# A change to a kernel

A Trainium2 kernel in raw Bass. Each change is traced through the code before it is run; then its result is given, and at the end why.

## The inputs

From the reference program:

~~~python
kernel_name = 'mk_seq_postln_d2_jaxref_r8_b38f14'
~~~

The reference program's inputs, by name, type and shape:

~~~text
L0_attn_x: float32 [1, 2048, 128]
L0_attn_w_qkv: float32 [3072, 128]
L0_attn_w_out: float32 [128, 1024]
L0_ffn_W1: float32 [128, 512]
L0_ffn_b1: float32 [512]
L0_ffn_W2: float32 [512, 128]
L0_ffn_b2: float32 [128]
L1_attn_dn_g: float32 [128]
L1_attn_dn_b: float32 [128]
L1_attn_gates_w: float32 [128, 384]
L1_attn_gates_b: float32 [384]
L1_attn_lr_w: float32 [128, 1]
L1_attn_lr_b: float32 [1]
L1_attn_out_w: float32 [128, 128]
L1_attn_out_b: float32 [128]
L1_attn_mn_g: float32 [128]
L1_attn_mn_b: float32 [128]
L1_attn_w1: float32 [128, 128]
L1_attn_b1: float32 [128]
L1_attn_w2: float32 [128, 128]
L1_attn_b2: float32 [128]
L1_ffn_routing_token: float32 [128]
L1_ffn_gamma_l: float32 [128]
L1_ffn_w1_l: float32 [64, 128]
L1_ffn_b1_l: float32 [64]
L1_ffn_w2_l: float32 [128, 64]
L1_ffn_b2_l: float32 [128]
L1_ffn_gamma_h: float32 [128]
L1_ffn_w1_h: float32 [512, 128]
L1_ffn_b1_h: float32 [512]
L1_ffn_w2_h: float32 [128, 512]
L1_ffn_b2_h: float32 [128]
~~~

## The kernel

This version passes the check below. Parts that the changes do not touch are left out, as marked.

~~~python
from contextlib import ExitStack
import numpy as np
import concourse.bass as bass
from concourse import mybir
F32 = mybir.dt.float32
BF16 = mybir.dt.bfloat16
I32 = mybir.dt.int32
ALU = mybir.AluOpType
ACT = mybir.ActivationFunctionType
AX_X = mybir.AxisListType.X
P = 128
def static(v):
    return isinstance(v, int)
def wait(eng, sem, value):
    if static(value) and value <= 0:
        return
    eng.wait_ge(sem, value)
def rope_tables(tokens, dim):
    half = dim // 2
    inv = (1.0 / 10000.0 ** (np.arange(0, dim, 2, dtype=np.float32) / np.float32(dim))).astype(np.float32)
    angle = np.outer(np.arange(tokens, dtype=np.float32), inv).astype(np.float32)
    cos, sin = np.cos(angle).T, np.sin(angle).T
    return (np.concatenate([cos] * 4).astype(np.float32),
            np.concatenate([-sin, sin, -sin, sin]).astype(np.float32))
def band_masks(window, blocked):
    q, k = np.arange(P)[:, None], np.arange(P)[None, :]
    own = (k <= q) & (q - k <= window)
    before = (q < window) & (k >= P - window) & (q - (k - P) <= window)
    out = np.stack([np.where(own, 0.0, blocked), np.where(own | before, 0.0, blocked)])
    return out.transpose(1, 0, 2).copy()
def level_masks(size, levels):
    i, j = np.arange(P)[:, None], np.arange(P)[None, :]
    out = []
    for _ in range(levels):
        out.append((i // (2 * size) == j // (2 * size)) & (i // size < j // size))
        size *= 2
    return np.stack(out).astype(np.float32).transpose(1, 0, 2).copy()
def build(nc, x, w_q, w_q_swapped, w_k, w_k_swapped, w_v, w_o, late_weights, row_vectors, kv_bias, out, late):
    T, C = x.shape
    INNER = w_v.shape[1]
    D = 64
    WINDOW = 32
    H = INNER // D
    NB = T // P
    G = 4
    GH = H // G
    PAIRS = GH // 2
    KEEP = P - WINDOW
    SCALE = float(D) ** -0.5
    BLOCKED = -1e9
    NCH = INNER // P
    UNITS = NB * G
    TG = T // 512
    GB = NB // TG
    NF = (late["b_f1"][1] - late["b_f1"][0])
    NHF = (late["b_h1"][1] - late["b_h1"][0])
    LF = late["w_l1"][1] - late["w_l1"][0]
    KVW = 2 * C + 1
    SUB = 16
    NSUB = P // SUB
    NLEV = 3
    HEAVY = 128
    EFFECTIVE = HEAVY * 9.0 / 8.0
    DESCENT = 50
    REBASE = (12, 24, 36)
    CAP = 80.0
    EPS = 1e-5
    assert SUB << NLEV == P and GB * TG == NB and NSUB * NB == P
    cos_np, sin_np = rope_tables(T, D)
    cos_dram = nc.inline_tensor(cos_np, name="rope_cos").ap()
    sin_dram = nc.inline_tensor(sin_np, name="rope_sin").ap()
    mask_np = band_masks(WINDOW, BLOCKED).astype(mybir.dt.np(BF16))
    mask_dram = nc.inline_tensor(mask_np, name="band_masks").ap()
    ident_dram = nc.inline_tensor(np.eye(P, dtype=np.float32), name="identity_f").ap()
    level_dram = nc.inline_tensor(level_masks(SUB, NLEV), name="level_masks").ap()
    before_dram = nc.inline_tensor(np.triu(np.ones((P, P), np.float32), 1), name="tokens_before").ap()
    with ExitStack() as ctx:
        scope = [ctx]
        def sb(name, shape, dt=F32):
            return scope[0].enter_context(nc.sbuf_tensor(name, shape, dt))
        def bank(name):
            return ctx.enter_context(nc.psum_tensor(name, [P, 512], F32))
        def sem(name):
            return ctx.enter_context(nc.semaphore(name))
        ident = sb("ident", [P, P])
        expo = sb("expo", [P, NB])
# ... lines 87 to 89 left out
        W = {n: late_sb[:, a:b] for n, (a, b) in late.items() if n != "end"}
# ... lines 91 to 94 left out
        before = sb("before", [P, P])
        first = ExitStack()
        scope[0] = first
        x_sb = sb("x_sb", [P, NB, C])
        ident_bf = sb("ident_bf", [P, P], BF16)
        masks = sb("masks", [P, 2, P], BF16)
        cos = sb("cos", [P, T])
        sin = sb("sin", [P, T])
        wq = sb("wq", [P, INNER])
        wqs = sb("wqs", [P, INNER])
        wk = sb("wk", [P, INNER])
        wks = sb("wks", [P, INNER])
        wv = sb("wv", [P, INNER])
        wo = sb("wo", [P, NCH, C])
        xn = sb("xn", [P, NB, C])
        xnT = sb("xnT", [P, T])
        xv = sb("xv", [P, P])
        stat = sb("stat", [P, NB])
        mean2 = sb("mean2", [P, NB])
        rms = sb("rms", [P, NB])
        junk = sb("junk", [P, C])
        t_cos = sb("t_cos", [P, 2, 4, P])
        t_sin = sb("t_sin", [P, 2, 4, P])
        qk = sb("qk", [P, G, 4, P])
        k_tail = sb("k_tail", [P, G, PAIRS, WINDOW])
        k_diff = sb("k_diff", [P, G, PAIRS, WINDOW])
        negmax = sb("negmax", [P, 2, 2, PAIRS])
        total = sb("total", [P, 2, 2, PAIRS])
        inv_total = sb("inv_total", [P, 2, 2, PAIRS])
# ... lines 124 to 131 left out
        XA = sb("XA", [P, NB, C])
        XB = sb("XB", [P, NB, C])
        XC = sb("XC", [P, NB, C])
        XD = sb("XD", [P, NB, C])
        XE = sb("XE", [P, NB, C])
# ... lines 137 to 154 left out
        BT = sb("BT", [P, NLEV, NB, P])
# ... lines 156 to 198 left out
        sel = sb("sel", [P, NB])
        score = sb("score", [P, NB])
        blocks_out = nc.dram_tensor("blocks_out", [NSUB, NB, SUB, SUB], F32).ap()
        blocks_in = nc.dram_tensor("blocks_in", [NSUB, NB, SUB, SUB], F32).ap()
        S_banks = ctx.enter_context(nc.psum_tensor("S", [P, 2, 4, P], F32))
        S = S_banks[:, :, 0:PAIRS, :]
        QK, QKS = bank("QK"), bank("QKS")
        PT = bank("PT")
        V_bank, Y_bank = bank("V"), bank("Y")
        V_ps, Y_ps = V_bank[:, 0:GH * D], Y_bank[:, 0:C]
        O_ps = bank("O")
        B = [S_banks[:, 0].rearrange("p a k -> p (a k)"), S_banks[:, 1].rearrange("p a k -> p (a k)"),
             QK[:], QKS[:], PT[:], V_bank[:], Y_bank[:], O_ps[:]]
        ld_x = sem("ld_x")
        ld_w = sem("ld_w")
        ld_t = sem("ld_t")
        stored = sem("stored")
        dve_step = sem("dve_step")
        pool_step = sem("pool_step")
        act_step = sem("act_step")
        sumsq_done = sem("sumsq_done")
        rms_done = sem("rms_done")
        xn_done = sem("xn_done")
        xt_done = sem("xt_done")
        xnT_done = sem("xnT_done")
# ... lines 224 to 232 left out
        mul_done = sem("mul_done")
        rope_done = sem("rope_done")
# ... lines 235 to 247 left out
        scaled_done = sem("scaled_done")
        sum_done = sem("sum_done")
# ... lines 250 to 347 left out
        kset = sem("kset")
        pool_sum = sem("pool_sum")
        dstart = sem("dstart")
        block = ctx.enter_context(nc.Block())
        @block.sync
        def _(sp):
            for h in range(2):
                sp.dma_start(x_sb[:, 8 * h:8 * h + 8, :],
                             x[1024 * h:1024 * h + 1024, :].rearrange("(n p) c -> p n c", p=P)).then_inc(ld_x, 16)
            sp.dma_start(ident[:], ident_dram).then_inc(ld_x, 16)
            sp.dma_start(masks[:], mask_dram).then_inc(ld_x, 16)
            for dst, src in ((wq, w_q), (wqs, w_q_swapped), (wk, w_k), (wks, w_k_swapped), (wv, w_v)):
                sp.dma_start(dst[:], src).then_inc(ld_w, 16)
            sp.dma_start(wo[:], w_o.rearrange("(n p) c -> p n c", p=P)).then_inc(ld_w, 16)
            for h in range(2):
                cols = slice(h * T // 2, (h + 1) * T // 2)
                sp.dma_start(cos[:, cols], cos_dram[:, cols]).then_inc(ld_t, 16)
                sp.dma_start(sin[:, cols], sin_dram[:, cols]).then_inc(ld_t, 16)
            sp.dma_start(late_sb[:], late_weights).then_inc(ld_late, 16)
            sp.dma_start(rows[:].rearrange("p a c -> p (a c)"), row_vectors.unsqueeze(0).broadcast_to([P, 6 * C])).then_inc(ld_late, 16)
            sp.dma_start(kv_b[:], kv_bias.unsqueeze(0).broadcast_to([P, KVW])).then_inc(ld_late, 16)
            sp.dma_start(lmask[:], level_dram).then_inc(ld_late, 16)
            sp.dma_start(before[:], before_dram).then_inc(ld_late, 16)
            sp.wait_ge(gram_done, TG)
            for j in range(NSUB):
                r = slice(SUB * j, SUB * j + SUB)
                sp.dma_start(blocks_out[j].rearrange("n r k -> r n k"), gram[r, :, r]).then_inc(blocks_kept, 16)
            sp.wait_ge(blocks_kept, 16 * NSUB)
            sp.dma_start(l16[:], blocks_out.rearrange("j n r k -> (j n) r k")).then_inc(l16_done, 16)
            sp.wait_ge(x16_done, 1)
            sp.dma_start(blocks_in.rearrange("j n k r -> (j n) k r"), x16[:]).then_inc(inverses_kept, 16)
            sp.wait_ge(inverses_kept, 16)
            sp.wait_ge(zeroed, 1)
            for j in range(NSUB):
                r = slice(SUB * j, SUB * j + SUB)
                sp.dma_start(invT[r, :, r], blocks_in[j].rearrange("n k r -> k n r")).then_inc(invT_ld, 16)
            out_v = out.rearrange("(n p) c -> p n c", p=P)
            for q in range(TG):
                sp.wait_ge(out_ready, q + 1)
                sp.dma_start(out_v[:, GB * q:GB * q + GB], XA[:, GB * q:GB * q + GB]).then_inc(stored, 16)
            sp.wait_ge(stored, 16 * TG)
        @block.tensor
        def _(pe):
            def project_qk(n, g, tok):
                wait(pe, mul_done, n)
                for j, (a, b) in enumerate(((wq, wqs), (wk, wks))):
                    for pr in range(PAIRS):
                        f = slice((PAIRS * g + pr) * P, (PAIRS * g + pr + 1) * P)
                        c = slice((PAIRS * j + pr) * P, (PAIRS * j + pr + 1) * P)
                        nc.tensor.matmul(QK[:, c], a[:, f], xnT[:, tok], start=True, stop=True)
                        last = nc.tensor.matmul(QKS[:, c], b[:, f], xnT[:, tok], start=True, stop=True)
                last.then_inc(qk_ps, 1)
            def project_v(n, g, b):
                pe.wait_ge(xv_done, b + 1)
                wait(pe, v_own_done, n)
                nc.tensor.matmul(V_ps, xv[:], wv[:, g * GH * D:(g + 1) * GH * D], start=True,
                                 stop=True).then_inc(v_ps, 1)
            def scores(u, g, variant):
                s = S
                pe.wait_ge(rope_done, u + 1)
                wait(pe, exp_done, u)
                for e in range(2):
# ... lines 410 to 422 left out
            def transpose_probs(u, g):
                pe.wait_ge(norm_done, u + 1)
                wait(pe, probsT_done, u)
                for h in range(GH):
                    last = nc.tensor.transpose(PT[:, h * P:(h + 1) * P], probs[:, g % 2, h % 2, h // 2, :], ident[:])
                last.then_inc(probsT_ps, 1)
            def attend(u, g):
                pe.wait_ge(probsT_done, u + 1)
                pe.wait_ge(v_mix_done, u + 1)
                wait(pe, oT_done, u)
                for h in range(GH):
                    r = slice(D * (h % 2), D * (h % 2) + D)
                    c = (h // 2) * P
                    nc.tensor.matmul(O_ps[r, c + WINDOW:c + P], v_own[:, g, h, :],
                                     probsT[:, g % 2, h, WINDOW:P], start=True, stop=True)
                    last = nc.tensor.matmul(O_ps[r, c:c + WINDOW], v_mix[:, g, h, :],
                                            probsT[:, g % 2, h, 0:WINDOW], start=True, stop=True)
                last.then_inc(o_ps, 1)
            def project_out(b):
                pe.wait_ge(oT_done, G * b + G)
                wait(pe, r1_done, b)
                for n in range(NCH):
                    last = nc.tensor.matmul(Y_ps, oT[:, n, :], wo[:, n, :], start=(n == 0), stop=(n == NCH - 1))
                last.then_inc(y_ps, 1)
            def u_par(g):
                return g % 2
            def steps(b):
                fixed = static(b)
                for g in range(G):
                    u = b * G + g
                    if not fixed or b < NB:
                        scores(u, g, 0 if fixed and b == 0 else 1)
                    if not fixed or b < NB - 1:
                        project_qk(u + G, g, bass.ts(b + 1, P))
                    if not fixed or 1 <= u <= UNITS:
                        transpose_probs(u - 1, (g - 1) % G)
                    if g == 2 and (not fixed or b >= 1):
                        project_out(b - 1)
                    if not fixed or 2 <= u <= UNITS + 1:
                        attend(u - 2, (g - 2) % G)
                    if not fixed or u + 2 < UNITS:
                        project_v(u + 2, (g + 2) % G, b + (g + 2) // G)
            pe.wait_ge(ld_x, 64)
            for n in range(NB):
                pe.wait_ge(xn_done, n + 1)
                nc.tensor.transpose((QK if n % 8 < 4 else QKS)[:, (n % 4) * P:(n % 4 + 1) * P], xn[:, n, :],
                                    ident[:]).then_inc(xt_done, 1)
                if n == 7:
                    pe.wait_ge(xnT_done, 2)
            pe.wait_ge(xnT_done, 4)
            pe.wait_ge(ld_w, 96)
            pe.wait_ge(scaled_done, 1)
            for g in range(G):
                project_qk(g, g, slice(0, P))
            for g in range(2):
                project_v(g, g, 0)
            pe.wait_ge(cast_done, 1)
            steps(0)
            steps(1)
            with pe.Fori(2, NB - 1) as b:
                steps(b)
            steps(NB - 1)
            steps(NB)
            tok = lambda n: slice(n * P, (n + 1) * P)
            grp = lambda q: slice(q * 512, (q + 1) * 512)
            def to_channels(stage, q, src, arrived, count):
                t = stage * TG + q
                pe.wait_ge(arrived, count)
                wait(pe, tr_done, t - 1)
                for i in range(GB):
                    last = nc.tensor.transpose(B[t % 2][:, tok(i)], src(GB * q + i), ident[:])
                last.then_inc(tr_ps, 1)
            pe.wait_ge(ld_late, 80)
            def hidden1(q):
                pe.wait_ge(tr_done, q + 1)
                for j in range(NF):
                    n = NF * q + j
                    wait(pe, hid_done, n - 3)
                    nc.tensor.matmul(B[2 + j], W["w_f1"][:, tok(j)], hT[:, grp(q)], start=True,
                                     stop=True).then_inc(hid_ps, 1)
            def out1(q):
                pe.wait_ge(hid_done, NF * (q + 1))
                wait(pe, r2_done, q - 1)
                for i in range(GB):
                    for j in range(NF):
                        last = nc.tensor.matmul(B[6 + q % 2][:, tok(i)], hid[:, j, tok(GB * q + i)],
                                                W["w_f2"][:, tok(j)], start=(j == 0), stop=(j == NF - 1))
                last.then_inc(y2_ps, 1)
# ... lines 511 to 631 left out
            for q in range(TG):
# ... lines 633 to 635 left out
                for j in range(NHF):
                    n = NHF * q + j
                    wait(pe, h1_done, n - 1)
                    nc.tensor.matmul(B[3 + n % 2], W["w_h1"][:, tok(j)], hT[:, grp(q)], start=True, stop=True).then_inc(h1_ps, 1)
            for q in range(TG):
                pe.wait_ge(l1_done, q + 1)
# ... lines 642 to 654 left out
            pe.wait_ge(kset, 2)
            nc.tensor.transpose(B[6][0:2, 0:P], ends[:], ident[:]).then_inc(redT_ps, 1)
            pe.wait_ge(redm_done, 2)
            nc.tensor.matmul(B[6][:, 0:2], ones[0:2, :], ends_d[:], start=True, stop=True).then_inc(ends_ps, 1)
# ... lines 659 to 671 left out
        def _(dve):
            count = [0]
            def chained(ins):
                count[0] += 1
                ins.then_inc(dve_step, 1)
                dve.wait_ge(dve_step, count[0])
            def rope_products(n, g, tok):
                dve.wait_ge(qk_ps, n + 1)
                wait(dve, rope_done, n - 1)
                b = g % 2
                nc.vector.tensor_tensor(t_cos[:, b], QK[:].rearrange("p (j t) -> p j t", j=4),
                                        cos[:, tok].unsqueeze(1).broadcast_to([P, 4, P]), ALU.mult)
                nc.vector.tensor_tensor(t_sin[:, b], QKS[:].rearrange("p (j t) -> p j t", j=4),
                                        sin[:, tok].unsqueeze(1).broadcast_to([P, 4, P]),
                                        ALU.mult).then_inc(mul_done, 1)
            def row_max(u, g):
                dve.wait_ge(scores_done, u + 1)
                nc.vector.tensor_reduce(negmax[:, g % 2], S, AX_X,
                                        ALU.max, negate=True).then_inc(max_done, 1)
            def normalise(u, g):
                dve.wait_ge(exp_done, u + 1)
                nc.vector.reciprocal(inv_total[:, g % 2], total[:, g % 2]).then_inc(inv_done, 1)
                dve.wait_ge(inv_done, u + 1)
                nc.vector.tensor_tensor(probs[:, g % 2], probs[:, g % 2],
                                        inv_total[:, g % 2].unsqueeze(3).broadcast_to([P, 2, PAIRS, P]),
                                        ALU.mult).then_inc(norm_done, 1)
            def keep_v_tail(n, g):
                wait(dve, o_ps, n - G + 1)
                nc.vector.tensor_copy(v_mix[KEEP:P, g], v_own[KEEP:P, g]).then_inc(v_tail_done, 1)
            def mix_v(n, g):
                dve.wait_ge(v_own_done, n + 1)
                nc.vector.tensor_copy(v_mix[0:KEEP, g], v_own[0:KEEP, g]).then_inc(v_mix_done, 1)
            def residual(b, tile):
                dve.wait_ge(y_ps, b + 1)
                nc.vector.tensor_tensor(r1[:, tile, :], x_sb[:, tile, :], Y_ps.unsqueeze(1), ALU.add).then_inc(r1_done, 1)
            def steps(b):
                fixed = static(b)
                for g in range(G):
                    u = b * G + g
                    if not fixed or b < NB:
                        row_max(u, g)
                    if g == 3 and (not fixed or b >= 1):
                        residual(b - 1, bass.ds(b - 1, 1))
                    if not fixed or 1 <= u <= UNITS:
                        normalise(u - 1, (g - 1) % G)
                    if not fixed or b < NB - 1:
                        rope_products(u + G, g, bass.ts(b + 1, P))
                    if not fixed or u < UNITS:
                        mix_v(u, g)
                    if not fixed or u + 1 < UNITS:
                        keep_v_tail(u + 1, (g + 1) % G)
            dve.wait_ge(ld_x, 64)
            nc.vector.memset(v_own[:], 0.0).then_inc(zero_done, 1)
            for n in range(NB):
                last = nc.vector.tensor_tensor_reduce(out=junk[:], in0=x_sb[:, n, :], in1=x_sb[:, n, :], scale=1.0,
                                               scalar=0.0, op0=ALU.mult, op1=ALU.add, accum_out=stat[:, n:n + 1])
                chained(last)
            nc.vector.tensor_copy(ident_bf[:], ident[:]).then_inc(cast_done, 1)
            nc.vector.tensor_scalar(mean2[:], stat[:], 1.0 / C, 1e-6, ALU.mult, ALU.add).then_inc(sumsq_done, 1)
            dve.wait_ge(rms_done, 1)
            for n in range(NB):
                nc.vector.tensor_scalar(xn[:, n, :], x_sb[:, n, :], rms[:, n:n + 1], None, ALU.mult).then_inc(xn_done, 1)
            dve.wait_ge(ld_t, 64)
            for g in range(G):
                rope_products(g, g, slice(0, P))
            dve.wait_ge(zero_done, 1)
            keep_v_tail(0, 0)
            steps(0)
            steps(1)
            with dve.Fori(2, NB - 1) as b:
                steps(b)
            steps(NB - 1)
# ... lines 744 to 746 left out
            def inverse_roots():
                roots[0] += 1
                dve.wait_ge(rsq_out, roots[0])
            def variances():
                dve.wait_ge(mv_all, mv_count[0])
                nc.vector.tensor_scalar(var_eps[:], mv[:, :, 1], EPS, None, ALU.add).then_inc(rsq_in, 1)
                inverse_roots()
            mv_count = [0]
            def statistics(src, n0, n1):
                for n in range(n0, n1):
                    last = nc.vector.bn_stats(bns[:, n, :], src[:, n, :])
                chained(last)
                for n in range(n0, n1):
                    nc.vector.bn_aggr(mv[:, n, :], bns[:, n, :]).then_inc(mv_all, 1)
                mv_count[0] += n1 - n0
            def standardise(dst, src, done):
                for n in range(NB):
                    nc.vector.tensor_scalar(dst[:, n, :], src[:, n, :], mv[:, n, 0:1], rstd[:, n:n + 1], ALU.subtract,
                                            ALU.mult).then_inc(done, 1)
            bank4 = lambda b: B[b].rearrange("p (n c) -> p n c", n=GB)
            spread = lambda v: v.unsqueeze(1).broadcast_to([P, GB, C])
# ... lines 768 to 771 left out
            for q in range(TG):
                dve.wait_ge(y2_ps, q + 1)
                dve.wait_ge(x1b_done, q + 1)
                nc.vector.tensor_tensor(XC[:, grp(q)], bank4(6 + q % 2), XB[:, grp(q)], ALU.add).then_inc(r2_done, 1)
                dve.wait_ge(r2_done, q + 1)
                statistics(XC, GB * q, GB * q + GB)
# ... lines 778 to 873 left out
            def exponentials_from_base():
                marks[0] += 1
                nc.vector.tensor_scalar(args[:], s_tok[:], base[:], CAP, ALU.subtract, ALU.min).then_inc(arg_done, 1)
                dve.wait_ge(f_done, marks[0])
# ... lines 878 to 934 left out
        def _(act):
            def exponentials(u, g):
                act.wait_ge(max_done, u + 1)
                wait(act, probsT_ps, u - 1)
                for e in range(2):
                    for pr in range(PAIRS):
                        last = nc.scalar.activation(probs[:, g % 2, e, pr, :], S[:, e, pr, :], ACT.Exp,
                                                    bias=negmax[:, g % 2, e, pr:pr + 1],
                                                    accum_out=total[:, g % 2, e, pr:pr + 1])
                last.then_inc(exp_done, 1)
            def keep_probsT(u, g):
                act.wait_ge(probsT_ps, u + 1)
                wait(act, o_ps, u - 1)
                nc.scalar.copy(probsT[:, g % 2], PT[:].rearrange("p (h q) -> p h q", h=GH)).then_inc(probsT_done, 1)
            def keep_v(n, g):
                act.wait_ge(v_ps, n + 1)
                act.wait_ge(v_tail_done, n + 1)
                nc.scalar.copy(v_own[:, g], V_ps.rearrange("p (h d) -> p h d", h=GH)).then_inc(v_own_done, 1)
            def keep_oT(u, g, b):
                act.wait_ge(o_ps, u + 1)
                wait(act, y_ps, b)
                nc.scalar.copy(oT[:, PAIRS * g:PAIRS * g + PAIRS, :],
                               O_ps[:, 0:PAIRS * P].rearrange("p (n q) -> p n q", n=PAIRS)).then_inc(oT_done, 1)
            def stage_x(b, tok):
                wait(act, v_ps, b * G)
                nc.scalar.copy(xv[:], xnT[:, tok]).then_inc(xv_done, 1)
            def steps(b):
                fixed = static(b)
                for g in range(G):
                    u = b * G + g
                    if not fixed or 3 <= u <= UNITS + 2:
                        keep_oT(u - 3, (g - 3) % G, b - (1 if g < 3 else 0))
                    if g == 2 and (not fixed or b < NB - 1):
                        stage_x(b + 1, bass.ts(b + 1, P))
                    if not fixed or b < NB:
                        exponentials(u, g)
                    if not fixed or u + 1 < UNITS:
                        keep_v(u + 1, (g + 1) % G)
                    if not fixed or 1 <= u <= UNITS:
                        keep_probsT(u - 1, (g - 1) % G)
            for q in range(4):
                act.wait_ge(xt_done, 4 * q + 4)
                nc.scalar.copy(xnT[:, 512 * q:512 * q + 512], (QK, QKS)[q % 2][:]).then_inc(xnT_done, 1)
            act.wait_ge(xnT_done, 4)
            act.wait_ge(ld_w, 96)
            for w in (wq, wqs):
                last = nc.scalar.mul(w[:], w[:], SCALE)
            last.then_inc(scaled_done, 1)
            stage_x(0, slice(0, P))
            keep_v(0, 0)
            steps(0)
            steps(1)
            with act.Fori(2, NB - 1) as b:
                steps(b)
            steps(NB - 1)
            steps(NB)
            grp = lambda q: slice(q * 512, (q + 1) * 512)
            bank4 = lambda b: B[b].rearrange("p (n c) -> p n c", n=GB)
            def from_transposes(stage, q, dst, scale=None, bias=None):
                t = stage * TG + q
                act.wait_ge(tr_ps, t + 1)
                if scale is None:
                    nc.scalar.copy(dst[:, grp(q)], B[t % 2]).then_inc(tr_done, 1)
                else:
                    nc.scalar.activation(dst[:, grp(q)], B[t % 2], ACT.Identity, bias=bias, scale=scale).then_inc(tr_done, 1)
            act.wait_ge(ld_late, 80)
            nc.scalar.mul(W["w_l1"], W["w_l1"], W["gam_l"]).then_inc(gam_done, 1)
            nc.scalar.mul(W["w_h1"], W["w_h1"], W["gam_h"]).then_inc(gam_done, 1)
            for q in range(TG + 1):
                if q < TG:
# ... lines 1005 to 1012 left out
            for n in range(NB):
# ... lines 1014 to 1016 left out
                act.wait_ge(asq, n + 1)
            nc.scalar.copy(act_one[:], act_junk[:, 0, 0:1]).then_inc(rsq_in, 1)
            khT_flat = khT[:].rearrange("p n c -> p (n c)")
            for q in range(TG):
                from_transposes(2, q, khT_flat)
            for q in range(TG):
                act.wait_ge(gram_ps, q + 1)
                nc.scalar.copy(gram[:, GB * q:GB * q + GB], bank4(6 + q % 2)).then_inc(gram_done, 1)
            for q in range(TG):
                act.wait_ge(ix_ps, q + 1)
                nc.scalar.copy(inv[:, GB * q:GB * q + GB], bank4(q % 2)).then_inc(ix_done, 1)
            for l in range(NLEV):
                for q in range(TG):
                    t = l * TG + q
                    act.wait_ge(bx_ps, t + 1)
                    if l > 0:
                        act.wait_ge(invT_done, (l - 1) * TG + q + 1)
                    nc.scalar.copy(bx[:, GB * q:GB * q + GB], bank4(2 + q % 2)).then_inc(bx_done, 1)
            for m in range(NB // 2):
                act.wait_ge(wv_ps, m + 1)
                nc.scalar.copy(wv2[:, 2 * m:2 * m + 2], B[m % 2].rearrange("p (n c) -> p n c", n=2)).then_inc(wv_done, 1)
            for m in range(NB // 2):
                act.wait_ge(aq_ps, m + 1)
                nc.scalar.mul(naq[:, 2 * m:2 * m + 2], B[2 + m % 2].rearrange("p (n c) -> p n c", n=2), -1.0).then_inc(aq_done, 1)
            act.wait_ge(z_ps, 1)
            nc.scalar.copy(zT[:], B[2][:, 0:C + 1]).then_inc(zb_done, 1)
            act.wait_ge(zb_done, 1)
            nc.scalar.copy(z_bias[:], zT[:, C:C + 1].broadcast_to([P, C])).then_inc(zb_done, 1)
            act.wait_ge(e_ps, 1)
            nc.scalar.copy(e_sb[:], B[3][:, 0:C]).then_inc(e_done, 1)
            for q in range(TG):
                from_transposes(3, q, hT, W["mn_g"], W["mn_b"])
# ... lines 1049 to 1051 left out
            for n in range(NB):
                act.wait_ge(x6_done, n + 1)
                nc.scalar.activation(act_junk[:, n % 2], XA[:, n, :], ACT.Square, accum_out=nsq[:, n:n + 1]).then_inc(sq_done, 1)
                act.wait_ge(sq_done, n + 1)
            for q in range(TG):
# ... lines 1057 to 1068 left out
                act.wait_ge(ln_in, m + 1)
                nc.scalar.activation(log_a[:], log_in[:], ACT.Ln).then_inc(ln_done, 1)
            act.wait_ge(strict_done, 1)
            nc.scalar.activation(escore[:], score[:], ACT.Exp).then_inc(score_done, 1)
        @block.gpsimd
        def _(pool):
            def rope_sum(n, g):
                b = g % 2
                nc.gpsimd.tensor_copy(k_tail[:, g], qk[:, g, PAIRS:, KEEP:]).then_inc(tail_done, 1)
                pool.wait_ge(tail_done, n + 1)
                pool.wait_ge(mul_done, n + 1)
                wait(pool, scores_done, n - G + 1)
                nc.gpsimd.tensor_tensor(qk[:, g], t_cos[:, b], t_sin[:, b], ALU.add).then_inc(sum_done, 1)
                pool.wait_ge(sum_done, n + 1)
                nc.gpsimd.tensor_tensor(k_diff[:, g], k_tail[:, g], qk[:, g, PAIRS:, KEEP:],
                                        ALU.subtract).then_inc(rope_done, 1)
            nc.gpsimd.memset(expo[:], -0.5).then_inc(pool_step, 1)
            nc.gpsimd.memset(qk[:], 0.0).then_inc(pool_step, 1)
            pool.wait_ge(pool_step, 2)
            pool.wait_ge(sumsq_done, 1)
            nc.gpsimd.tensor_tensor(rms[:], mean2[:], expo[:], ALU.pow).then_inc(rms_done, 1)
            for g in range(G):
                rope_sum(g, g)
            def steps(b):
                for g in range(G):
                    rope_sum(b * G + g + G, g)
            steps(0)
            steps(1)
            with pool.Fori(2, NB - 1) as b:
                steps(b)
            grp = lambda q: slice(GB * q, GB * q + GB)
            spread = lambda v: v.unsqueeze(1).broadcast_to([P, GB, C])
            roots = [0]
            def inverse_root():
                roots[0] += 1
                pool.wait_ge(rsq_in, roots[0])
                nc.gpsimd.tensor_tensor(rstd[:], var_eps[:], expo[:], ALU.pow).then_inc(rsq_out, 1)
            pool.wait_ge(ld_late, 80)
            inverse_root()
            for q in range(TG):
                pool.wait_ge(x1_done, GB * (q + 1))
                nc.gpsimd.tensor_tensor(XB[:, grp(q)], XA[:, grp(q)], spread(row["b_f2"]), ALU.add).then_inc(x1b_done, 1)
            inverse_root()
            inverse_root()
            nc.gpsimd.memset(invT[:], 0.0).then_inc(zeroed, 1)
            nc.gpsimd.memset(ones[:], 1.0).then_inc(kset, 1)
            nc.gpsimd.memset(kth[:], 1.0 / EFFECTIVE).then_inc(kset, 1)
            inverse_root()
            pool.wait_ge(gram_done, TG)
            for l in range(1, NLEV):
                pool.wait_ge(bt_done, l)
                nc.gpsimd.tensor_tensor(BT[:, l], gram[:], lmask[:, l:l + 1, :].broadcast_to([P, NB, P]),
                                        ALU.mult).then_inc(bt_done, 1)
            inverse_root()
            for q in range(TG):
                pool.wait_ge(x3_done, q + 1)
                nc.gpsimd.tensor_tensor(XC[:, grp(q)], XD[:, grp(q)], XA[:, grp(q)], ALU.add).then_inc(pool_sum, 1)
                pool.wait_ge(pool_sum, q + 1)
                nc.gpsimd.tensor_tensor(XC[:, grp(q)], XC[:, grp(q)], spread(row["b_m2"]), ALU.add).then_inc(x32_done, 1)
            inverse_root()
            inverse_root()
            for q in range(TG):
                nc.gpsimd.tensor_tensor(XC[:, grp(q)], XA[:, grp(q)], spread(row["b_l2"]), ALU.add).then_inc(x6b_done, 1)
            inverse_root()
def lay_out(inputs):
    f = {k: np.asarray(v) for k, v in inputs.items()}
    channels = f["L0_attn_x"].shape[2]
    inner = f["L0_attn_w_out"].shape[1]
    w_q, w_k, w_v = (np.ascontiguousarray(f["L0_attn_w_qkv"][i * inner:(i + 1) * inner].T) for i in range(3))
    def swapped(w):
        return np.ascontiguousarray(w.reshape(channels, inner // 64, 2, 32)[:, :, ::-1].reshape(channels, inner))
    def chunks(w):
        return w.reshape(-1, P, w.shape[1]).transpose(1, 0, 2).reshape(P, -1)
    def column(v):
        if v.shape[0] < P:
            v = np.concatenate([v, np.zeros(P - v.shape[0], v.dtype)])
        return v.reshape(-1, P).T
    def padded(w):
        return np.concatenate([w, np.zeros((P - w.shape[0], w.shape[1]), w.dtype)])
# ... lines 1148 to 1159 left out
    late, at = {}, 0
    for name, a in parts:
        late[name] = (at, at + a.shape[1])
        at += a.shape[1]
    late["end"] = (at, at)
    arrays = {
        "x": f["L0_attn_x"].reshape(-1, channels),
        "w_q": w_q, "w_q_swapped": swapped(w_q), "w_k": w_k, "w_k_swapped": swapped(w_k), "w_v": w_v,
        "w_o": np.ascontiguousarray(f["L0_attn_w_out"].T),
        "late_weights": np.ascontiguousarray(np.concatenate([a for _, a in parts], 1)),
        "row_vectors": np.concatenate([f["L0_ffn_b2"], f["L1_attn_out_b"], f["L1_attn_b2"], f["L1_ffn_b2_l"],
                                       f["L1_ffn_b2_h"], f["L1_ffn_routing_token"]]),
        "kv_bias": np.concatenate([gates_b[channels:], f["L1_attn_lr_b"]]),
    }
    return arrays, late
def kernel(**inputs):
    import concourse.bacc as bacc
    from concourse.bass_utils import run_bass_kernel_spmd
    arrays, late = lay_out(inputs)
    nc = bacc.Bacc("TRN2", target_bir_lowering=False, num_devices=1)
    args = {n: nc.dram_tensor(n, a.shape, F32, kind="ExternalInput").ap() for n, a in arrays.items()}
    tokens, channels = arrays["x"].shape
    out = nc.dram_tensor("out", (tokens, channels), F32, kind="ExternalOutput").ap()
    build(nc, out=out, late=late, **args)
    r = run_bass_kernel_spmd(nc, [arrays], core_ids=[0])
    return r.results[0]["out"].reshape(np.asarray(inputs["L0_attn_x"]).shape)
~~~

## The check

Each version is built for the chip and then run in the instruction-level simulator with its race detector on. The run must end, and the outputs must be finite and agree with the reference within bounds. A version can fail by a data race, a semaphore race, a deadlock, NaN or inf, wrong values, a read of memory that it has not written, or a refusal by the build. The simulator fills memory that was never written with NaN and refuses most reads of bytes that still belong to an earlier tile.

## Change 1, to the kernel above

~~~diff
--- before.py
+++ after.py
@@ -21,7 +21,7 @@
     angle = np.outer(np.arange(tokens, dtype=np.float32), inv).astype(np.float32)
     cos, sin = np.cos(angle).T, np.sin(angle).T
     return (np.concatenate([cos] * 4).astype(np.float32),
-            np.concatenate([-sin, sin, -sin, sin]).astype(np.float32))
+            np.concatenate([sin, -sin, sin, -sin]).astype(np.float32))
 def band_masks(window, blocked):
     q, k = np.arange(P)[:, None], np.arange(P)[None, :]
     own = (k <= q) & (q - k <= window)
@@ -35,7 +35,7 @@
         out.append((i // (2 * size) == j // (2 * size)) & (i // size < j // size))
         size *= 2
     return np.stack(out).astype(np.float32).transpose(1, 0, 2).copy()
-def build(nc, x, w_q, w_q_swapped, w_k, w_k_swapped, w_v, w_o, late_weights, row_vectors, kv_bias, out, late):
+def build(nc, x, w_q, w_k, w_v, w_o, late_weights, row_vectors, kv_bias, out, late):
     T, C = x.shape
     INNER = w_v.shape[1]
     D = 64
@@ -101,9 +101,7 @@
         cos = sb("cos", [P, T])
         sin = sb("sin", [P, T])
         wq = sb("wq", [P, INNER])
-        wqs = sb("wqs", [P, INNER])
         wk = sb("wk", [P, INNER])
-        wks = sb("wks", [P, INNER])
         wv = sb("wv", [P, INNER])
         wo = sb("wo", [P, NCH, C])
         xn = sb("xn", [P, NB, C])
@@ -112,9 +110,9 @@
         stat = sb("stat", [P, NB])
         mean2 = sb("mean2", [P, NB])
         rms = sb("rms", [P, NB])
-        junk = sb("junk", [P, C])
-        t_cos = sb("t_cos", [P, 2, 4, P])
-        t_sin = sb("t_sin", [P, 2, 4, P])
+        t_cos = sb("t_cos", [P, G, 4, P])
+        t_sin = sb("t_sin", [P, G, 4, P])
+        t_swap = sb("t_swap", [P, G, 4, P])
         qk = sb("qk", [P, G, 4, P])
         k_tail = sb("k_tail", [P, G, PAIRS, WINDOW])
         k_diff = sb("k_diff", [P, G, PAIRS, WINDOW])
@@ -202,16 +200,19 @@
         blocks_in = nc.dram_tensor("blocks_in", [NSUB, NB, SUB, SUB], F32).ap()
         S_banks = ctx.enter_context(nc.psum_tensor("S", [P, 2, 4, P], F32))
         S = S_banks[:, :, 0:PAIRS, :]
-        QK, QKS = bank("QK"), bank("QKS")
+        QK = [bank("QK0"), bank("QK1")]
         PT = bank("PT")
         V_bank, Y_bank = bank("V"), bank("Y")
         V_ps, Y_ps = V_bank[:, 0:GH * D], Y_bank[:, 0:C]
         O_ps = bank("O")
+        XT_ps = [PT, O_ps]
         B = [S_banks[:, 0].rearrange("p a k -> p (a k)"), S_banks[:, 1].rearrange("p a k -> p (a k)"),
-             QK[:], QKS[:], PT[:], V_bank[:], Y_bank[:], O_ps[:]]
-        ld_x = sem("ld_x")
-        ld_w = sem("ld_w")
-        ld_t = sem("ld_t")
+             QK[0][:], QK[1][:], PT[:], V_bank[:], Y_bank[:], O_ps[:]]
+        ld_x = [sem(f"ld_x{q}") for q in range(TG)]
+        ld_ident, ld_masks, ld_wq, ld_wk, ld_wv, ld_wo = (sem("ld_" + n) for n in
+                                                          ("ident", "masks", "wq", "wk", "wv", "wo"))
+        ld_rope = [sem(f"ld_rope{q}") for q in range(2)]
+        swapped = [sem(f"swapped{g}") for g in range(G)]
         stored = sem("stored")
         dve_step = sem("dve_step")
         pool_step = sem("pool_step")
@@ -351,23 +352,37 @@
         block = ctx.enter_context(nc.Block())
         @block.sync
         def _(sp):
-            for h in range(2):
-                sp.dma_start(x_sb[:, 8 * h:8 * h + 8, :],
-                             x[1024 * h:1024 * h + 1024, :].rearrange("(n p) c -> p n c", p=P)).then_inc(ld_x, 16)
-            sp.dma_start(ident[:], ident_dram).then_inc(ld_x, 16)
-            sp.dma_start(masks[:], mask_dram).then_inc(ld_x, 16)
-            for dst, src in ((wq, w_q), (wqs, w_q_swapped), (wk, w_k), (wks, w_k_swapped), (wv, w_v)):
-                sp.dma_start(dst[:], src).then_inc(ld_w, 16)
-            sp.dma_start(wo[:], w_o.rearrange("(n p) c -> p n c", p=P)).then_inc(ld_w, 16)
-            for h in range(2):
-                cols = slice(h * T // 2, (h + 1) * T // 2)
-                sp.dma_start(cos[:, cols], cos_dram[:, cols]).then_inc(ld_t, 16)
-                sp.dma_start(sin[:, cols], sin_dram[:, cols]).then_inc(ld_t, 16)
+            def load_x(q):
+                sp.dma_start(x_sb[:, GB * q:GB * q + GB, :],
+                             x[512 * q:512 * q + 512, :].rearrange("(n p) c -> p n c", p=P)).then_inc(ld_x[q], 16)
+            def swap_halves(n, g, b):
+                sp.wait_ge(mul_done, n + 1)
+                for r in range(0, P, D // 2):
+                    other = r ^ (D // 2)
+                    sp.dma_start(t_swap[other:other + D // 2, g], t_sin[r:r + D // 2, g]).then_inc(swapped[g], 16)
+            load_x(0)
+            sp.dma_start(ident[:], ident_dram).then_inc(ld_ident, 16)
+            for h, cols in enumerate((slice(0, P), slice(P, T))):
+                sp.dma_start(cos[:, cols], cos_dram[:, cols]).then_inc(ld_rope[h], 16)
+                sp.dma_start(sin[:, cols], sin_dram[:, cols]).then_inc(ld_rope[h], 16)
+                if h == 0:
+                    sp.dma_start(masks[:], mask_dram).then_inc(ld_masks, 16)
+                    for q in range(1, TG):
+                        load_x(q)
             sp.dma_start(late_sb[:], late_weights).then_inc(ld_late, 16)
             sp.dma_start(rows[:].rearrange("p a c -> p (a c)"), row_vectors.unsqueeze(0).broadcast_to([P, 6 * C])).then_inc(ld_late, 16)
             sp.dma_start(kv_b[:], kv_bias.unsqueeze(0).broadcast_to([P, KVW])).then_inc(ld_late, 16)
             sp.dma_start(lmask[:], level_dram).then_inc(ld_late, 16)
             sp.dma_start(before[:], before_dram).then_inc(ld_late, 16)
+            for g in range(G):
+                swap_halves(g, g, 0)
+            def swap_steps(b):
+                for g in range(G):
+                    swap_halves(b * G + g + G, g, b + 1)
+            swap_steps(0)
+            swap_steps(1)
+            with sp.Fori(2, NB - 1) as b:
+                swap_steps(b)
             sp.wait_ge(gram_done, TG)
             for j in range(NSUB):
                 r = slice(SUB * j, SUB * j + SUB)
@@ -389,13 +404,12 @@
         @block.tensor
         def _(pe):
             def project_qk(n, g, tok):
-                wait(pe, mul_done, n)
-                for j, (a, b) in enumerate(((wq, wqs), (wk, wks))):
+                wait(pe, mul_done, n - 1)
+                for j, w in enumerate((wq, wk)):
                     for pr in range(PAIRS):
                         f = slice((PAIRS * g + pr) * P, (PAIRS * g + pr + 1) * P)
                         c = slice((PAIRS * j + pr) * P, (PAIRS * j + pr + 1) * P)
-                        nc.tensor.matmul(QK[:, c], a[:, f], xnT[:, tok], start=True, stop=True)
-                        last = nc.tensor.matmul(QKS[:, c], b[:, f], xnT[:, tok], start=True, stop=True)
+                        last = nc.tensor.matmul(QK[g % 2][:, c], w[:, f], xnT[:, tok], start=True, stop=True)
                 last.then_inc(qk_ps, 1)
             def project_v(n, g, b):
                 pe.wait_ge(xv_done, b + 1)
@@ -462,20 +476,29 @@
                         attend(u - 2, (g - 2) % G)
                     if not fixed or u + 2 < UNITS:
                         project_v(u + 2, (g + 2) % G, b + (g + 2) // G)
-            pe.wait_ge(ld_x, 64)
-            for n in range(NB):
-                pe.wait_ge(xn_done, n + 1)
-                nc.tensor.transpose((QK if n % 8 < 4 else QKS)[:, (n % 4) * P:(n % 4 + 1) * P], xn[:, n, :],
-                                    ident[:]).then_inc(xt_done, 1)
-                if n == 7:
-                    pe.wait_ge(xnT_done, 2)
-            pe.wait_ge(xnT_done, 4)
-            pe.wait_ge(ld_w, 96)
+            def transpose_x(q):
+                for n in range(GB * q, GB * q + GB):
+                    pe.wait_ge(xn_done, n + 1)
+                    last = nc.tensor.transpose(XT_ps[q % 2][:, (n % 4) * P:(n % 4 + 1) * P], xn[:, n, :], ident[:])
+                last.then_inc(xt_done, 1)
+            pe.wait_ge(ld_ident, 16)
+            transpose_x(0)
+            pe.wait_ge(xnT_done, 1)
             pe.wait_ge(scaled_done, 1)
+            pe.wait_ge(ld_wk, 16)
             for g in range(G):
                 project_qk(g, g, slice(0, P))
+            pe.wait_ge(ld_wv, 16)
             for g in range(2):
                 project_v(g, g, 0)
+            transpose_x(1)
+            pe.wait_ge(xnT_done, 2)
+            for q in range(2, TG):
+                pe.wait_ge(xnT_done, q)
+                transpose_x(q)
+            pe.wait_ge(xnT_done, TG)
+            pe.wait_ge(ld_masks, 16)
+            pe.wait_ge(ld_wo, 16)
             pe.wait_ge(cast_done, 1)
             steps(0)
             steps(1)
@@ -677,13 +700,11 @@
                 dve.wait_ge(dve_step, count[0])
             def rope_products(n, g, tok):
                 dve.wait_ge(qk_ps, n + 1)
-                wait(dve, rope_done, n - 1)
-                b = g % 2
-                nc.vector.tensor_tensor(t_cos[:, b], QK[:].rearrange("p (j t) -> p j t", j=4),
-                                        cos[:, tok].unsqueeze(1).broadcast_to([P, 4, P]), ALU.mult)
-                nc.vector.tensor_tensor(t_sin[:, b], QKS[:].rearrange("p (j t) -> p j t", j=4),
-                                        sin[:, tok].unsqueeze(1).broadcast_to([P, 4, P]),
-                                        ALU.mult).then_inc(mul_done, 1)
+                wait(dve, rope_done, n - 3)
+                for dst, table in ((t_cos, cos), (t_sin, sin)):
+                    last = nc.vector.tensor_tensor(dst[:, g], QK[g % 2][:].rearrange("p (j t) -> p j t", j=4),
+                                                   table[:, tok].unsqueeze(1).broadcast_to([P, 4, P]), ALU.mult)
+                last.then_inc(mul_done, 1)
             def row_max(u, g):
                 dve.wait_ge(scores_done, u + 1)
                 nc.vector.tensor_reduce(negmax[:, g % 2], S, AX_X,
@@ -708,6 +729,10 @@
                 fixed = static(b)
                 for g in range(G):
                     u = b * G + g
+                    if not fixed or u + 1 < UNITS:
+                        keep_v_tail(u + 1, (g + 1) % G)
+                    if not fixed or u < UNITS:
+                        mix_v(u, g)
                     if not fixed or b < NB:
                         row_max(u, g)
                     if g == 3 and (not fixed or b >= 1):
@@ -716,24 +741,35 @@
                         normalise(u - 1, (g - 1) % G)
                     if not fixed or b < NB - 1:
                         rope_products(u + G, g, bass.ts(b + 1, P))
-                    if not fixed or u < UNITS:
-                        mix_v(u, g)
-                    if not fixed or u + 1 < UNITS:
-                        keep_v_tail(u + 1, (g + 1) % G)
-            dve.wait_ge(ld_x, 64)
             nc.vector.memset(v_own[:], 0.0).then_inc(zero_done, 1)
-            for n in range(NB):
-                last = nc.vector.tensor_tensor_reduce(out=junk[:], in0=x_sb[:, n, :], in1=x_sb[:, n, :], scale=1.0,
-                                               scalar=0.0, op0=ALU.mult, op1=ALU.add, accum_out=stat[:, n:n + 1])
+            GROUPS = ((0, GB), (GB, NB))
+            def square_sums(k):
+                n0, n1 = GROUPS[k]
+                for q in range(n0 // GB, n1 // GB):
+                    dve.wait_ge(ld_x[q], 16)
+                    for n in range(GB * q, GB * q + GB):
+                        last = nc.vector.tensor_tensor_reduce(out=xn[:, n, :], in0=x_sb[:, n, :], in1=x_sb[:, n, :],
+                                                              scale=1.0, scalar=0.0, op0=ALU.mult, op1=ALU.add,
+                                                              accum_out=stat[:, n:n + 1])
                 chained(last)
+                nc.vector.tensor_scalar(mean2[:, n0:n1], stat[:, n0:n1], 1.0 / C, 1e-6, ALU.mult,
+                                        ALU.add).then_inc(sumsq_done, 1)
+            def normalise_x(k):
+                dve.wait_ge(rms_done, k + 1)
+                for n in range(*GROUPS[k]):
+                    nc.vector.tensor_scalar(xn[:, n, :], x_sb[:, n, :], rms[:, n:n + 1], None, ALU.mult).then_inc(xn_done, 1)
+            square_sums(0)
+            dve.wait_ge(ld_ident, 16)
             nc.vector.tensor_copy(ident_bf[:], ident[:]).then_inc(cast_done, 1)
-            nc.vector.tensor_scalar(mean2[:], stat[:], 1.0 / C, 1e-6, ALU.mult, ALU.add).then_inc(sumsq_done, 1)
-            dve.wait_ge(rms_done, 1)
-            for n in range(NB):
-                nc.vector.tensor_scalar(xn[:, n, :], x_sb[:, n, :], rms[:, n:n + 1], None, ALU.mult).then_inc(xn_done, 1)
-            dve.wait_ge(ld_t, 64)
-            for g in range(G):
+            normalise_x(0)
+            square_sums(1)
+            dve.wait_ge(ld_rope[0], 32)
+            for g in range(2):
                 rope_products(g, g, slice(0, P))
+            normalise_x(1)
+            for g in range(2, G):
+                rope_products(g, g, slice(0, P))
+            dve.wait_ge(ld_rope[1], 32)
             dve.wait_ge(zero_done, 1)
             keep_v_tail(0, 0)
             steps(0)
@@ -972,15 +1008,20 @@
                         keep_v(u + 1, (g + 1) % G)
                     if not fixed or 1 <= u <= UNITS:
                         keep_probsT(u - 1, (g - 1) % G)
-            for q in range(4):
-                act.wait_ge(xt_done, 4 * q + 4)
-                nc.scalar.copy(xnT[:, 512 * q:512 * q + 512], (QK, QKS)[q % 2][:]).then_inc(xnT_done, 1)
-            act.wait_ge(xnT_done, 4)
-            act.wait_ge(ld_w, 96)
-            for w in (wq, wqs):
-                last = nc.scalar.mul(w[:], w[:], SCALE)
-            last.then_inc(scaled_done, 1)
+            def keep_xnT(q):
+                act.wait_ge(xt_done, q + 1)
+                nc.scalar.copy(xnT[:, 512 * q:512 * q + 512], XT_ps[q % 2][:]).then_inc(xnT_done, 1)
+            for dst, src, sem_ in ((wq, w_q, ld_wq), (wk, w_k, ld_wk), (wv, w_v, ld_wv)):
+                act.dma_start(dst[:], src).then_inc(sem_, 16)
+            act.dma_start(wo[:], w_o.rearrange("(n p) c -> p n c", p=P)).then_inc(ld_wo, 16)
+            act.wait_ge(ld_wq, 16)
+            nc.scalar.mul(wq[:], wq[:], SCALE).then_inc(scaled_done, 1)
+            keep_xnT(0)
+            act.wait_ge(xnT_done, 1)
             stage_x(0, slice(0, P))
+            for q in range(1, TG):
+                keep_xnT(q)
+            act.wait_ge(xnT_done, TG)
             keep_v(0, 0)
             steps(0)
             steps(1)
@@ -1072,26 +1113,27 @@
             nc.scalar.activation(escore[:], score[:], ACT.Exp).then_inc(score_done, 1)
         @block.gpsimd
         def _(pool):
-            def rope_sum(n, g):
-                b = g % 2
+            def rope_sum(n, g, b):
                 nc.gpsimd.tensor_copy(k_tail[:, g], qk[:, g, PAIRS:, KEEP:]).then_inc(tail_done, 1)
                 pool.wait_ge(tail_done, n + 1)
                 pool.wait_ge(mul_done, n + 1)
+                pool.wait_ge(swapped[g], 64 * (b + 1))
                 wait(pool, scores_done, n - G + 1)
-                nc.gpsimd.tensor_tensor(qk[:, g], t_cos[:, b], t_sin[:, b], ALU.add).then_inc(sum_done, 1)
+                nc.gpsimd.tensor_tensor(qk[:, g], t_cos[:, g], t_swap[:, g], ALU.add).then_inc(sum_done, 1)
                 pool.wait_ge(sum_done, n + 1)
                 nc.gpsimd.tensor_tensor(k_diff[:, g], k_tail[:, g], qk[:, g, PAIRS:, KEEP:],
                                         ALU.subtract).then_inc(rope_done, 1)
             nc.gpsimd.memset(expo[:], -0.5).then_inc(pool_step, 1)
             nc.gpsimd.memset(qk[:], 0.0).then_inc(pool_step, 1)
             pool.wait_ge(pool_step, 2)
-            pool.wait_ge(sumsq_done, 1)
-            nc.gpsimd.tensor_tensor(rms[:], mean2[:], expo[:], ALU.pow).then_inc(rms_done, 1)
+            for k, (n0, n1) in enumerate(((0, GB), (GB, NB))):
+                pool.wait_ge(sumsq_done, k + 1)
+                nc.gpsimd.tensor_tensor(rms[:, n0:n1], mean2[:, n0:n1], expo[:, n0:n1], ALU.pow).then_inc(rms_done, 1)
             for g in range(G):
-                rope_sum(g, g)
+                rope_sum(g, g, 0)
             def steps(b):
                 for g in range(G):
-                    rope_sum(b * G + g + G, g)
+                    rope_sum(b * G + g + G, g, b + 1)
             steps(0)
             steps(1)
             with pool.Fori(2, NB - 1) as b:
@@ -1135,8 +1177,6 @@
     channels = f["L0_attn_x"].shape[2]
     inner = f["L0_attn_w_out"].shape[1]
     w_q, w_k, w_v = (np.ascontiguousarray(f["L0_attn_w_qkv"][i * inner:(i + 1) * inner].T) for i in range(3))
-    def swapped(w):
-        return np.ascontiguousarray(w.reshape(channels, inner // 64, 2, 32)[:, :, ::-1].reshape(channels, inner))
     def chunks(w):
         return w.reshape(-1, P, w.shape[1]).transpose(1, 0, 2).reshape(P, -1)
     def column(v):
@@ -1164,7 +1204,7 @@
     late["end"] = (at, at)
     arrays = {
         "x": f["L0_attn_x"].reshape(-1, channels),
-        "w_q": w_q, "w_q_swapped": swapped(w_q), "w_k": w_k, "w_k_swapped": swapped(w_k), "w_v": w_v,
+        "w_q": w_q, "w_k": w_k, "w_v": w_v,
         "w_o": np.ascontiguousarray(f["L0_attn_w_out"].T),
         "late_weights": np.ascontiguousarray(np.concatenate([a for _, a in parts], 1)),
         "row_vectors": np.concatenate([f["L0_ffn_b2"], f["L1_attn_out_b"], f["L1_attn_b2"], f["L1_ffn_b2_l"],
~~~

### Trace

1. Hunks in diff order.
 - `rope_tables`: the sin rows become `[sin, -sin, sin, -sin]`.
 - `build` and the SBUF list: `w_q_swapped`, `w_k_swapped`, `wqs`, `wks` and `junk` go; `t_cos` and `t_sin` get G slots; `t_swap` is new.
 - PSUM: `QK` becomes two banks, and `XT_ps = [PT, O_ps]`.
 - Semaphores: `ld_x[q]`, one each for ident, masks and the weights, `ld_rope[h]`, `swapped[g]`.
 - sync: split loads, plus `swap_halves` DMAs from `t_sin` to `t_swap`.
 - tensor: `project_qk` uses one bank and waits `n - 1`; the prologue is reordered around `transpose_x`.
 - vector: `rope_products` uses slot g; `keep_v_tail` and `mix_v` move up; square sums come in two groups.
 - scalar: weight DMAs, `keep_xnT`, and a new prologue order.
 - gpsimd: `rope_sum` adds `t_swap` and waits `swapped[g]`; rms comes in two parts.
 - host: the swapped weights are removed.

2. Is the sign table right? Formerly row r received q[r^32] times table[r], with table -sin on rows 0..31. Now `t_sin[r]` is q[r] times the new table[r], and it lands at row `other = r ^ 32`. Row 0 thus gets q[32] times new[32] = -sin, as before; row 32 gets q[0] times +sin. `SCALE` is applied to `wq`, which feeds both products. The values agree.

3. Are `t_sin` and `t_swap` reused safely? Unit n of slot g waits `rope_done, n - 3`, so unit n-4 of the same slot has finished. For n = 4 the wait is 1, for n = 30 it is 27, for n = 63 it is 60. Unit n-4's `rope_sum` itself waited for its four DMAs, so `t_sin` has been read. The DMA of unit n waits `mul_done, n + 1`, which follows that DVE wait, so the old `t_swap` has been read too.

4. Does `swapped[g]` count properly? The loop `range(0, P, D // 2)` runs r = 0, 32, 64, 96, giving four DMAs of 16, or 64 per unit. The pool waits 64 for the first unit of each slot, 128 in `steps(0)`, and 1024 in the last loop trip, b = 14. The next round cannot start until the pool has passed, by step 3. Each wait is for a full total. The four destinations cover all 128 partitions.

5. Are the QK banks safe? `project_qk(n)` writes `QK[g % 2]` after `mul_done >= n - 1`, so unit n-2, the bank's last reader, is finished. While DVE reads unit n, PE writes the other bank. The four matmuls of a unit write disjoint 128-column ranges, each with start and stop, so nothing accumulates between them.

6. Are the PT and O banks free for the x transposes? q = 0 goes to PT and q = 1 to O. q = 2 waits `xnT_done` 2, q = 3 waits 3, and `steps(0)` comes after `xnT_done` TG = 4. No pair overlaps in a bank, provided the prologue advances.

7. Does the prologue advance? PE runs, in order:
 - `transpose_x(0)`, then `pe.wait_ge(xnT_done, 1)`;
 - `project_qk` for g = 0..3;
 - `project_v(0, 0, 0)` and `project_v(1, 1, 0)`;
 - only then `transpose_x(1)`.
 DVE does `square_sums(0)` and `normalise_x(0)`, so `xn_done` reaches 4 and the first transposes run. `xt_done` becomes 1, ACT's `keep_xnT(0)` makes `xnT_done` 1, and `stage_x(0, ...)` makes `xv_done` 1.
 `project_qk(0)` and `(1)` need no `mul_done`; n = 2 needs 1 and n = 3 needs 2. DVE supplies both through `rope_products` 0 and 1, after `square_sums(1)`, which waits only for loads. So PE passes all four projections.

8. What does `project_v` wait for? The lines are `pe.wait_ge(xv_done, b + 1)` and `wait(pe, v_own_done, n)`. For n = 0 the first is met and the second is skipped, so `v_ps` becomes 1. For n = 1 the second is a real wait, `v_own_done >= 1`.

9. Who raises `v_own_done`? In the printed code it is `keep_v` on ACT, at `nc.scalar.copy(v_own[:, g], ...).then_inc(v_own_done, 1)`. The DVE memset of `v_own` raises `zero_done` instead. The new ACT order is `stage_x(0, ...)`, then `for q in range(1, TG): keep_xnT(q)`, then `act.wait_ge(xnT_done, TG)`, and only then `keep_v(0, 0)`.

10. Can ACT reach `keep_v(0, 0)`? `keep_xnT(1)` waits `xt_done >= 2`. The printed increments of `xt_done` are one per `transpose_x`, on its last transpose, and the second comes from `transpose_x(1)`. PE places that after `project_v(1, 1, 0)`, which is stopped at `v_own_done >= 1`. The cycle is therefore:
 - PE holds at `v_own_done` 0, wanting 1;
 - ACT holds at `xt_done` 1, wanting 2.
 Each needed increment lies behind the other engine's wait.

11. Could another path break the cycle? PE's pull-ahead concerns weight loads; the Trainium skill states that matmuls keep program order, and the transpose is a matmul. ACT's queue is strict FIFO. DVE can go on to `normalise_x(1)`, `rope_products` 2 and 3, and `keep_v_tail(0, 0)`, so `v_tail_done` reaches 1, but that touches neither semaphore in the cycle. In the old order all x transposes preceded the V projections and `keep_v(0, 0)` directly followed `stage_x`, so the same wait in `project_v` was met.

12. Is anything met before that point? `xn` serves as scratch for the squared products, and `normalise_x` rewrites it after `rms_done`, which follows the `chained` wait. `stat`, `mean2` and `rms` are read only in slices already written. PE waits `ld_wk`, `scaled_done` and `ld_wv` before using those weights. `ld_rope[0]` at 32 covers both table slices for the first block. The DMAs from ACT and the SBUF-to-SBUF copies are legal operands. SBUF grows by 16 KiB for the rope buffers, less two weights and `junk`; with lines left out the total cannot be formed.

13. In the steady loop, `keep_v_tail(u + 1)` moved ahead still waits `o_ps >= u - 2`, which PE supplies in step u-1. `mix_v(u)` needs `keep_v(u)`, issued in ACT's step u-1. These close, but the run would not get that far.

14. Weighing: a wait cycle between PE and ACT in the prologue holds on every schedule, and no earlier race, bad value or unwritten read was found. The forecast is a hang, with PE at `v_own_done >= 1` and ACT at `xt_done >= 2`.

Verdict before the run: it deadlocks (chance of passing: 2 in 100).

### Result

The version deadlocked.

~~~text
DeadlockException: Deadlock detected!
simulate(): machine quiescent with 22 timeline(s) still parked — deadlock:
  core 0 I-2037: parked on SemWait { wait: SyncWait { sync_type: semaphore, id: 138, ant_name: Some("v_own_done"), wait_mode: sem_ge_imm, wait_value: Some(1), wait_reg: None }, receive_overhead_ns: 7 }
  core 0 I-233: parked on SemWait { wait: SyncWait { sync_type: semaphore, id: 138, ant_name: Some("v_own_done"), wait_mode: sem_ge_imm, wait_value: Some(1), wait_reg: None }, receive_overhead_ns: 29 }
  core 0 I-3456: parked on SemWait { wait: SyncWait { sync_type: semaphore, id: 123, ant_name: Some("xt_done"), wait_mode: sem_ge_imm, wait_value: Some(2), wait_reg: None }, receive_overhead_ns: 8 }
[cut]
~~~

## Trying a fix

Step 10 found this: I-2037 and I-233 park at `v_own_done` 1 and I-3456 at `xt_done` 2; the list is cut. ACT must issue `keep_v(0, 0)` before the `keep_xnT` loop, which keeps PE's new order.

~~~diff
--- before.py
+++ after.py
@@ -1020,8 +1020,8 @@
             act.wait_ge(xnT_done, 1)
             stage_x(0, slice(0, P))
+            keep_v(0, 0)
             for q in range(1, TG):
                 keep_xnT(q)
             act.wait_ge(xnT_done, TG)
-            keep_v(0, 0)
             steps(0)
             steps(1)
~~~

`keep_v(0, 0)` needs `v_ps` 1, raised by the first `project_v`, and `v_tail_done` 1, for which DVE needs only loads, `rms_done` 2 and `qk_ps` 4. Neither rests on `xt_done` 2, so PE then reaches `transpose_x(1)`. No count or space changes. The steady loop has not run yet: the swap buffers, banks and moved `v_mix` copies close when recounted, but left-out lines and a hidden second fault remain a modest risk. Chance of passing: 87 in 100.

The patched version passed the check.

The run confirms that the prologue advances and the check passes; the patched version was not run on a chip. The patch cures the fault. `keep_xnT(1)` now comes after `keep_v(0, 0)`. With PE's order kept, this adds no requirement: `transpose_x(1)`, which raises `xt_done` to 2, already stands behind the `v_own_done` wait that `keep_v(0, 0)` meets. "ACT must issue" is too strong, since PE could transpose first. The list "only loads, `rms_done` 2 and `qk_ps` 4" omits `dve_step` 2 and `zero_done`, which DVE raises itself.

## Why change 1 failed

The deciding rule comes from the code: two in-order queues stop for good when the increment that each awaits stands behind the other's wait. Before the change the transposes came first on PE and `keep_v(0, 0)` directly followed `stage_x`. A chip would hang too (not run): the Trainium skill's "Debugging Trainium Hangs" lists unsatisfiable semaphore waits as a cause, and its PSUM page makes ScalarE's queue strict FIFO.

The trace in hindsight. The forecast before the run of change 1 was right. Steps 8 to 10 decided it.

One side remark is false. Step 7 says `square_sums(1)` "waits only for loads". It also waits on `dve_step` through `chained(last)`, to 2 on that second call. DVE's own reduction raises that semaphore, so `rope_products` 0 and 1 still follow and the outcome stands.

Step 9's search covered printed code alone. The parked waits on `v_own_done` settle that nothing in the left-out lines raised it in time. Step 13 expected the steady loop to close, and the patched version ran through it.

To carry over. When work is reordered on any engine, follow the queues in their new order and check that no waits form a cycle, each with its increment behind the next one's wait. Count the waits inside helpers too, such as `project_v` that are skipped on the first call and real on the second.
